# A change to a kernel

A Trainium2 kernel in raw Bass. Each change is traced through the code before it is run; then its result is given, and at the end why.

## The inputs

From the reference program:

~~~python
kernel_name = 'mk_adj_resnorm_d1_adj_r2_7becdf'
_drawn_inputs = setup_inputs
def setup_inputs(seed: int=0):
    np.random.seed(seed)
    _w = jnp.asarray
    def _rec_inputs():
        import jax
        import jax.numpy as jnp
        _gk = jax.random.key(seed)
        x = -0.0002928 + 1 * jax.random.normal(jax.random.fold_in(_gk, 1), (64, 128, 256), jnp.float32)
        _a = jax.random.bernoulli(jax.random.fold_in(_gk, 2), 0.125, (64, 128, 128))
        _a = jnp.logical_or(_a, jnp.swapaxes(_a, -1, -2))
        _a = jnp.logical_or(_a, jnp.eye(128, dtype=bool))
        adj = _a.astype(jnp.int32)
        return (x, adj)
    x, adj = _rec_inputs()
    def _L0_gnn_setup():
        import jax, jax.numpy as jnp
        import numpy as np
        L = 3
        D = 256
        B, N = (8, 512)
        EPS = 1e-05
        def layernorm(x, gamma, beta):
            mu = jnp.mean(x, axis=-1, keepdims=True)
            var = jnp.var(x, axis=-1, keepdims=True)
            return (x - mu) * jax.lax.rsqrt(var + EPS) * gamma + beta
        key = jax.random.key(seed)
        ks = jax.random.split(key, 12)
        s = 1.0 / np.sqrt(D)
        node_features = jax.random.normal(ks[0], (B, N, D), dtype=jnp.float32)
        adjacency_matrix = jax.random.randint(ks[1], (B, N, N), 0, 2, dtype=jnp.int32)
        return {'node_features': node_features, 'adjacency_matrix': adjacency_matrix, 'attn_w': jax.random.normal(ks[2], (L, 2 * D), dtype=jnp.float32) * (1.0 / np.sqrt(2 * D)), 'attn_b': jax.random.normal(ks[3], (L,), dtype=jnp.float32) * 0.01, 'W1': jax.random.normal(ks[4], (L, D, 4 * D), dtype=jnp.float32) * s, 'b1': jnp.zeros((L, 4 * D), dtype=jnp.float32), 'W2': jax.random.normal(ks[5], (L, 4 * D, D), dtype=jnp.float32) * (1.0 / np.sqrt(4 * D)), 'b2': jnp.zeros((L, D), dtype=jnp.float32), 'g1': jnp.ones((L, D), dtype=jnp.float32), 'beta1': jnp.zeros((L, D), dtype=jnp.float32), 'g2': jnp.ones((L, D), dtype=jnp.float32), 'beta2': jnp.zeros((L, D), dtype=jnp.float32)}
    _L0_gnn_all = _L0_gnn_setup()
    _L0_gnn_in = {k: v for k, v in _L0_gnn_all.items() if k in ('attn_w', 'attn_b', 'W1', 'b1', 'W2', 'b2', 'g1', 'beta1', 'g2', 'beta2')}
    del _L0_gnn_all
    return {'x': x, 'adj': adj, 'L0_gnn_attn_w': _L0_gnn_in['attn_w'], 'L0_gnn_attn_b': _L0_gnn_in['attn_b'], 'L0_gnn_W1': _L0_gnn_in['W1'], 'L0_gnn_b1': _L0_gnn_in['b1'], 'L0_gnn_W2': _L0_gnn_in['W2'], 'L0_gnn_b2': _L0_gnn_in['b2'], 'L0_gnn_g1': _L0_gnn_in['g1'], 'L0_gnn_beta1': _L0_gnn_in['beta1'], 'L0_gnn_g2': _L0_gnn_in['g2'], 'L0_gnn_beta2': _L0_gnn_in['beta2']}
def setup_inputs(seed=0):
    import zlib
    import numpy as np
    out = dict(_drawn_inputs(seed))
    spreads = {'L0_gnn_b1': (0.0, 0.1),
     'L0_gnn_b2': (0.0, 0.1),
     'L0_gnn_g1': (1.0, 0.2),
     'L0_gnn_beta1': (0.0, 0.1),
     'L0_gnn_g2': (1.0, 0.2),
     'L0_gnn_beta2': (0.0, 0.1)}
    factors = {'L0_gnn_attn_b': 64.0}
    for name, (base, spread) in spreads.items():
        noise = np.random.default_rng([zlib.crc32(name.encode()), seed]).standard_normal(out[name].shape)
        drawn = base * np.exp(spread * noise) if base else spread * noise
        out[name] = jnp.asarray(drawn.astype(out[name].dtype))
    for name, factor in factors.items():
        out[name] = (out[name] * factor).astype(out[name].dtype)
    return out
~~~

## The kernel

This version passes the check below. Parts that the changes do not touch are left out, as marked.

~~~python
from contextlib import ExitStack
import concourse.bass as bass
from concourse import mybir
ALU = mybir.AluOpType
ACT = mybir.ActivationFunctionType
F32 = mybir.dt.float32
F32R = mybir.dt.float32r
I32 = mybir.dt.int32
AX_X = mybir.AxisListType.X
P = 128
EPS = 1e-5
MASKED = 1e30
SLOPE = 0.2
def gnn_layers_resnorm_kernel(nc, x, adj, attn_w, attn_b, W1, b1, W2, b2, g1, beta1, g2, beta2, y_dram):
    B, N, D = x.shape
    L, _, F = W1.shape
    G = 4
    NG = B // G
    U = L * NG
# ... lines 20 to 23 left out
    Q = 32
    C = P // Q
    assert N == P and T == 512 and NG == 16 and KD == 2 and KF == 8
    with ExitStack() as ctx:
# ... lines 28 to 41 left out
        w1_parts = nc.dram_tensor("w1_parts", [L - 1, 2, KD * F // T, P, T], F32, kind="Internal").ap()
        w2_parts = nc.dram_tensor("w2_parts", [L - 1, 2, KF * D // T, P, T], F32, kind="Internal").ap()
        z_parts = nc.dram_tensor("z_parts", [P, GD], F32, kind="Internal").ap()
# ... lines 45 to 83 left out
        zt_raw = sb("zt_raw", [P, C, G * KD, Q])
# ... lines 85 to 92 left out
        x_input = w2_raw[:, 0:G, :].rearrange("p b d -> p (b d)")
# ... lines 94 to 110 left out
        y_in = sem("y_in")
        stored = sem("stored")
# ... lines 113 to 149 left out
        z1_blocks_done = sem("z1_blocks_done")
        z1_stored = sem("z1_stored")
        zt_in = sem("zt_in")
# ... lines 153 to 156 left out
        ht_lo_done = sem("ht_lo_done")
# ... lines 158 to 167 left out
        x_step = sem("x_step")
# ... lines 169 to 172 left out
        res3_done = sem("res3_done")
# ... lines 174 to 176 left out
        y_done = sem("y_done")
        held = sem("held")
        LAST = (L - 1) * NG
# ... lines 180 to 182 left out
        def group(u):
            return u % NG
        def layer(u):
            return u // NG
        def xg(u):
            return X[:, bass.ds(group(u) * GD, GD)]
        def xb(u, b):
            return X[:, bass.ds(group(u) * GD + b * D, D)]
        def last_b(b):
            return X[:, b * D:(b + 1) * D]
        def row(params, u):
            return params[:, bass.ds(layer(u), 1), :].rearrange("p o d -> p (o d)")
        def rows4(params, u):
            return params[:, bass.ds(layer(u), 1), :].broadcast_to([P, G, D])
        def col(params, u, c):
            return params[:, bass.ds(layer(u), 1), c]
        def flat(tile):
            return tile[:, :, :].rearrange("p a b -> p (a b)")
        def by_quarter(tile):
            return tile[:, :, :].rearrange("p n (a r) -> p n a r", a=C)
        def by_graph(ap):
            return ap.rearrange("p (b d) -> p b d", b=G)
        def need(eng, semaphore, value):
            if not isinstance(value, int) or value > 0:
                eng.wait_ge(semaphore, value)
        def hold(eng, semaphore, value):
            need(eng, semaphore, value)
            if not isinstance(value, int):
                eng.sem_inc(held, 1)
        def run_steps(eng, start, step, finish):
            start()
            step(0, close=False, raw=1, head=True)
            for l in range(L - 1):
                step(l * NG + 1, piece=(l + 1, 1, 0))
                with eng.Fori(1, PIECES) as j:
                    step(l * NG + 1 + j, piece=(l + 1, 1, j))
                with eng.Fori(0, PIECES) as j:
                    step(l * NG + 1 + PIECES + j, piece=(l + 1, 2, j))
                with eng.Fori(1 + 2 * PIECES, NG - 1) as g:
# ... lines 222 to 237 stand in the diff
            eng.tensor_tensor(by_graph(xg(u)), by_graph(xg(u)), rows4(g2_rows, u), ALU.mult).then_inc(x_step, 1)
        def shift_x(eng, u):
            hold(eng, x_step, 2 * u + 2)
            eng.tensor_tensor(by_graph(xg(u)), by_graph(xg(u)), rows4(beta2_rows, u), ALU.add).then_inc(x_step, 1)
        ctx.enter_context(nc.allow_non_contiguous_dma(reason="3072 small parameters go down the partitions, once"))
        block = ctx.enter_context(nc.Block())
        def rows_of(src):
            return src.rearrange("(o l) d -> o l d", o=1).broadcast_to([P, L, src.shape[1]])
        @block.sync
        def _(sp):
# ... lines 248 to 250 left out
            def load_adj(u):
                need(sp, blocked_done, u)
                sp.dma_start(by_graph(adj_in[:, :]),
                             adj[bass.ds(group(u) * G, G), :, :].rearrange("b i j -> i b j")
# ... lines 255 to 263 left out
            def store_piece(l, which, j):
                n = 2 * PIECES * (l - 1) + PIECES * (which - 1) + j
                parts, raw = (w1_parts, w1_raw) if which == 1 else (w2_parts, w2_raw)
                sp.wait_ge(piece_hi_done, n + 1)
                sp.dma_start(parts[l - 1, 0, bass.ds(j, 1), :, :].rearrange("o p f -> p (o f)"), piece_hi[:, :].bitcast(F32)
                             ).then_inc(piece_stored, 16)
                hold(sp, piece_lo_done, n + 1)
                sp.dma_start(parts[l - 1, 1, bass.ds(j, 1), :, :].rearrange("o p f -> p (o f)"),
                             flat(raw)[:, bass.ds(j * T, T)]).then_inc(piece_stored, 16)
# ... lines 273 to 275 left out
                    sp.wait_ge(hid_mm, KF * (l * NG - 1) + (half + 1) * KF // 2)
                    for part, tile in enumerate((w1_hi, w1_lo)):
                        sp.dma_start(tile[:, :, half * T:(half + 1) * T].bitcast(F32),
                                     w1_parts[l - 1, part, :, :, :].rearrange("(k h) p f -> h p k f", k=KD)[half]
                                     ).then_inc(w1_half_in[half], 16)
            def load_w2(l):
                sp.wait_ge(mlp_mm, 2 * l * NG)
                for part, tile in enumerate((w2_hi, w2_lo)):
# ... lines 284 to 289 stand in the diff
                hold(sp, ht_lo_done, u)
                quarters = z_parts.rearrange("(a s) (c n) -> c s a n", a=C, c=C)
                for c in range(C):
                    sp.dma_start(zt_raw[c * Q:(c + 1) * Q, :, :, :].rearrange("p a n r -> p a (n r)"),
                                 quarters[c]).then_inc(zt_in, 16)
            def spread_sj(u):
                sp.wait_ge(sj_blocks_done, u - 1)
                sp.dma_start(sj_parts, sj_blocks[:, :]).then_inc(sj_stored, 16)
                hold(sp, neg_scores_done, u)
                hold(sp, sj_stored, 16 * (u - 1))
                sp.dma_start(sj_rows[:, :].rearrange("p (a n) -> p a n", a=C),
                             sj_parts.rearrange("(o a s) r -> o a s r", o=1, a=C)[:, :, 0:G, :]
                             .rearrange("o a b r -> o a (b r)").broadcast_to([P, C, G * Q])).then_inc(sj_in, 16)
            def start():
# ... lines 304 to 313 left out
                sp.dma_start(by_graph(adj_second[:, :]), adj[G:2 * G, :, :].rearrange("b i j -> i b j")
                             ).then_inc(adj_second_in, 16)
                load_x(2, 2, x_in[2])
                sp.wait_ge(rows_in, 16 * N_ROWS)
                sp.wait_ge(w2_in, 16)
                sp.wait_ge(adj_landed, 16)
                load_adj(2)
                attn_rows(1, L, x_in[3])
                load_x(4, 4, x_in[3])
                spread_sj(2)
                sp.wait_ge(adj_landed, 32)
# ... lines 325 to 332 stand in the diff
                    load_raw(raw)
                if piece is not None and piece[0] == 1 and piece[1] == 1:
                    j = piece[2]
# ... lines 336 to 359 stand in the diff
                    load_w1_halves(last_of + 1)
                if mix:
# ... lines 362 to 367 stand in the diff
            def finish():
                for i in range(2):
                    graphs = slice(B - G + i * G // 2, B - G + (i + 1) * G // 2)
                    sp.wait_ge(last_y_done[i], G // 2)
                    sp.dma_start(y_dram[graphs, :, :].rearrange("b i d -> i b d"),
                                 by_graph(X[:, 0:GD])[:, i * G // 2:(i + 1) * G // 2, :]).then_inc(stored, 16)
                sp.wait_ge(stored, 16 * (NG + 1))
            run_steps(sp, start, step, finish)
        @block.gpsimd
        def _(pool):
            def offsets(u):
                pool.wait_ge(blocked_done, u + 1)
                hold(pool, neg_si_done, u + 1)
                for b in range(G):
                    pool.tensor_scalar(offset[:, b * N:(b + 1) * N], offset[:, b * N:(b + 1) * N], MASKED,
                                       neg_si[:, b:b + 1], ALU.mult, ALU.add).then_inc(offset_done, 1)
            def split(raw, hi, lo, n, hi_done, lo_done):
                pool.tensor_scalar(hi, raw, 1.0, 0.0, ALU.mult, ALU.add).then_inc(hi_done, 1)
                pool.wait_ge(hi_done, n + 1)
                pool.tensor_tensor(lo, raw, hi.bitcast(F32), ALU.subtract).then_inc(lo_done, 1)
# ... lines 388 to 393 left out
            def split_piece(l, which, j):
                n = 2 * PIECES * (l - 1) + PIECES * (which - 1) + j
                raw, landed = (w1_raw, w1_in) if which == 1 else (w2_raw, w2_in)
                part = flat(raw)[:, bass.ds(j * T, T)]
                pool.wait_ge(landed, 16 * l + 16)
                hold(pool, piece_stored, 32 * n)
                pool.tensor_copy(piece_hi[:, :], part).then_inc(piece_hi_done, 1)
                hold(pool, piece_hi_done, n + 1)
                pool.tensor_tensor(part.bitcast(F32R), part, piece_hi[:, :].bitcast(F32), ALU.subtract
                                   ).then_inc(piece_lo_done, 1)
            def scales(n, first, moments_done, moments, scratch, norm_step, scratch_used):
                var, rstd, nmean, shift = (scratch[:, i, :] for i in range(4))
                pool.wait_ge(moments_done, G * n + G + first)
                hold(pool, scratch_used, G * n + first)
                pool.tensor_scalar(var, moments[:, :, 1], EPS, None, ALU.add).then_inc(norm_step, 1)
# ... lines 409 to 413 left out
            def scales1(u):
                scales(u, 0, moments1_done, moments1, scratch1, norm1_step, z1_done)
            def scales2(u):
                pool.wait_ge(x_step, 2 * u + 1)
                scales(u, 1, moments2_done, moments2, scratch2, norm2_step, z2_done)
            def normalise3(u):
                n = u - LAST
                scales(n, 0, moments3_done, moments3, scratch3, norm3_step, y_done)
                hold(pool, norm3_step, 4 * n + 4)
# ... lines 423 to 428 stand in the diff
                pool.tensor_tensor(last, last, rows4(beta2_rows, U - 1), ALU.add).then_inc(last_input_done, 1)
            def normalise_last(i):
                for b in range(i * G // 2, (i + 1) * G // 2):
                    pool.tensor_scalar(last_b(b), last_b(b), scratch3[:, 1, b:b + 1], scratch3[:, 3, b:b + 1],
                                       ALU.mult, ALU.add).then_inc(last_y_done[i], 1)
            def scale_residual(u):
                hold(pool, z1_done, G * u + G)
                pool.tensor_tensor(by_graph(xg(u)), by_graph(z1[:, :]), rows4(g1_rows, u), ALU.mult
                                   ).then_inc(q_step, 1)
            def shift_residual(u):
                pool.wait_ge(c1_done, 1)
                hold(pool, q_step, 2 * u + 1)
                pool.tensor_tensor(by_graph(xg(u)), by_graph(xg(u)), rows4(c1_rows, u), ALU.add
                                   ).then_inc(q_step, 1)
            def start():
# ... lines 444 to 446 left out
                for i, free in enumerate((z2_done, x_step)):
# ... lines 448 to 452 left out
                                       pattern=[[-1, P]], channel_multiplier=1).then_inc(ident_done, 1)
                pool.wait_ge(norm_const, 1)
                offsets(0)
                split_w1()
                offsets(1)
                scales1(0)
                offsets(2)
                pool.wait_ge(rows_in, 16 * N_ROWS)
# ... lines 461 to 489 stand in the diff
                n = U - 1 - LAST
                scales(n, 0, moments3_done, moments3, scratch3, norm3_step, y_done)
                pool.wait_ge(norm3_step, 4 * n + 4)
                normalise_last(1)
            run_steps(pool, start, step, finish)
        @block.scalar
        def _(act):
            def x_high(u):
                need(act, mix_mm, 2 * u)
                need(act, x_lo_done, u)
                act.activation(x_hi[:, :], xg(u), ACT.Copy).then_inc(x_hi_done, 1)
            def softmax_numerators(u):
                act.wait_ge(neg_max_done, u + 1)
                need(act, pt_mm, u)
                need(act, row_inv_done, u)
# ... lines 505 to 508 left out
            def pt_high(u):
                act.wait_ge(pt_mm, u + 1)
                need(act, mix_mm, 2 * u)
                need(act, pt_done, u)
                act.activation(pt_hi[:, :], ps_scores[:, :], ACT.Copy).then_inc(pt_hi_done, 1)
# ... lines 514 to 517 left out
            def normalise1(u):
                act.wait_ge(norm1_step, 4 * u + 4)
                if isinstance(u, int) and u == 1:
                    act.wait_ge(zt_mm, 1)
                else:
                    need(act, z1_blocks_done, u - 1)
                need(act, q_step, 2 * u - 1)
                normalise((lambda b: z1[:, b * D:(b + 1) * D]), (lambda b: res1[:, b * D:(b + 1) * D]), scratch1,
                          z1_done)
# ... lines 527 to 537 left out
            def h_high(u):
                hold(act, zt_in, 16 * C * u)
                for k in range(KD):
                    part = zt_raw[:, :, :, :].rearrange("p a (b k) r -> p k a b r", k=KD)[:, k]
                    act.activation(part, part, ACT.Identity, bias=col(beta1_cols, u, k), scale=col(g1_cols, u, k)
                                   ).then_inc(ht_step, 1)
                act.wait_ge(hid_mm, KF * u)
                act.wait_ge(ht_lo_done, u)
                hold(act, ht_step, KD * u + KD)
                act.activation(by_quarter(ht_hi), zt_raw[:, :, :, :].rearrange("p a n r -> p n a r"), ACT.Copy
                               ).then_inc(ht_hi_done, 1)
            def gelu(u, c):
                act.wait_ge(hid_mm, KF * u + c + 1)
                if c == 0:
                    need(act, mlp_mm, 2 * u)
# ... lines 553 to 558 left out
            def start():
# ... lines 560 to 577 left out
                softmax_numerators(0)
                pt_high(0)
                act.wait_ge(x_in[1], 16)
                x_high(1)
                normalise1(0)
                softmax_numerators(1)
                act.wait_ge(cols_in, 16 * N_COLS)
                first_h_high()
# ... lines 586 to 593 stand in the diff
                        if head and c == 1:
                            act.wait_ge(x_in[2], 16)
                            x_high(2)
                        if head and c == 4:
# ... lines 598 to 614 stand in the diff
                act.wait_ge(norm3_step, 4 * (U - 1 - LAST) + 4)
                for b in range(G // 2):
                    act.activation(last_b(b), last_b(b), ACT.Identity, bias=scratch3[:, 3, b:b + 1],
                                   scale=scratch3[:, 1, b:b + 1]).then_inc(last_y_done[0], 1)
            run_steps(act, start, step, finish)
        @block.vector
        def _(dve):
            def token_dots(u, part=None, late=0):
                first_units = isinstance(u, int) and u < 4
                if part != 1:
                    dve.wait_ge(x_in[min(u, 2) if first_units else 3], 16 if first_units else 48)
                    need(dve, x_late, 16 * late)
                    need(dve, neg_si_done, u)
                if part != 0:
                    if isinstance(u, int) and u <= 2:
                        need(dve, scores_mm, u)
                    else:
                        dve.wait_ge(sj_blocks_done, u - 2)
                for n in range(G if part == 1 else 0, G if part == 0 else 2 * G):
                    b = n % G
                    weights, dot = (wi_rows, si_raw) if n < G else (wj_rows, neg_sj)
                    need(dve, dots_done, 2 * G * u + n - 1)
# ... lines 637 to 640 left out
                if not (isinstance(u, int) and u < 2):
                    dve.wait_ge(dots_done, 2 * G * u + 2 * G)
                    need(dve, sj_stored, 16 * (u - 2))
                    dve.transpose(sj_blocks[:, :], neg_sj[:, :]).then_inc(sj_blocks_done, 1)
                dve.wait_ge(dots_done, 2 * G * u + G)
                need(dve, offset_done, G * u)
                dve.tensor_scalar(neg_si[:, :], si_raw[:, :], bias_attn[:, bass.ds(layer(u), 1)], None, ALU.subtract
                                  ).then_inc(neg_si_done, 1)
            def compare(u):
                second = isinstance(u, int) and u == 1
                if second:
                    dve.wait_ge(adj_second_in, 16)
                else:
                    dve.wait_ge(adj_landed, 16 if isinstance(u, int) and u == 0 else 16 * u)
                need(dve, neg_scores_done, u)
                dve.tensor_tensor(by_graph(offset[:, :]), by_graph(adj_second[:, :] if second else adj_in[:, :]),
                                  neg_ident[:, :].unsqueeze(1).broadcast_to([P, G, N]), ALU.is_le
                                  ).then_inc(blocked_done, 1)
            def masked_scores(u):
                first = isinstance(u, int) and u < 2
# ... lines 661 to 665 left out
                need(dve, prob_done, G * u)
                if first:
                    dve.tensor_tensor(neg_scores[:, :], ps_scores[:, :], offset[:, :], ALU.add
                                      ).then_inc(neg_scores_done, 1)
                else:
                    dve.tensor_tensor(neg_scores[:, :].rearrange("p (b a r) -> p b a r", b=G, a=C),
                                      sj_rows[:, :].rearrange("p (a b r) -> p b a r", b=G, a=C),
                                      offset[:, :].rearrange("p (b a r) -> p b a r", b=G, a=C), ALU.add
                                      ).then_inc(neg_scores_done, 1)
            def leaky_minimum(u):
# ... lines 676 to 679 left out
                dve.tensor_reduce(neg_max[:, :], by_graph(neg_scores[:, :]), AX_X, ALU.min).then_inc(neg_max_done, 1)
            def invert_sums(u):
                dve.wait_ge(prob_done, G * u + G)
                need(dve, res1_done, G * u)
                dve.reciprocal(row_inv[:, :], row_sum[:, :]).then_inc(row_inv_done, 1)
            def x_low(u):
                dve.wait_ge(x_hi_done, u + 1)
                need(dve, mix_mm, 2 * u)
                dve.tensor_tensor(x_lo[:, :], xg(u), x_hi[:, :].bitcast(F32), ALU.subtract).then_inc(x_lo_done, 1)
            def pt_low(u):
                dve.wait_ge(pt_hi_done, u + 1)
                need(dve, mix_mm, 2 * u)
                dve.tensor_tensor(pt_lo[:, :], ps_scores[:, :], pt_hi[:, :].bitcast(F32), ALU.subtract
                                  ).then_inc(pt_done, 1)
            def add_mix(u, i):
                if i == 0:
                    dve.wait_ge(row_inv_done, u + 1)
                    need(dve, z1_done, G * u)
                    if not (isinstance(u, int) and u < 2):
                        dve.wait_ge(z1_stored, 16 * (u - 1))
                dve.wait_ge(mix_mm, 2 * u + i + 1)
                for b in range(i * G // 2, (i + 1) * G // 2):
                    dve.scalar_tensor_tensor(res1[:, b * D:(b + 1) * D], ps_mix[:, b // 2, (b % 2) * D:(b % 2 + 1) * D],
                                             row_inv[:, b:b + 1], xb(u, b), ALU.mult, ALU.add).then_inc(res1_done, 1)
            def statistics(n, first, src, src_done, per_src, stats, stats_done, moments_done):
                need(dve, moments_done, G * n + first)
                for b in range(G):
                    if b % (G // per_src) == 0:
                        (hold if per_src == 1 else need)(dve, src_done, per_src * n + b // (G // per_src) + 1)
                    dve.bn_stats(stats[:, b, :], src(b)).then_inc(stats_done, 1)
            def aggregate(n, first, stats, stats_done, moments, moments_done, norm_step):
                need(dve, norm_step, 4 * n + first)
                hold(dve, stats_done, G * n + G)
                for b in range(G):
                    dve.bn_aggr(moments[:, b, :], stats[:, b, :]).then_inc(moments_done, 1)
            def statistics1(u):
                statistics(u, 0, (lambda b: res1[:, b * D:(b + 1) * D]), res1_done, G, stats1, stats1_done,
                           moments1_done)
            def aggregate1(u):
                aggregate(u, 0, stats1, stats1_done, moments1, moments1_done, norm1_step)
            def z_blocks(u):
                dve.wait_ge(z1_done, G * u + G)
                dve.transpose(res1[:, :].rearrange("p (c n r) -> p c n r", c=C, n=G * KD),
                              z1[:, :].rearrange("p (n c s) -> p c n s", n=G * KD, c=C)).then_inc(z1_blocks_done, 1)
# ... lines 724 to 729 left out
            def h_low(u):
                dve.wait_ge(ht_hi_done, u + 1)
                dve.wait_ge(hid_mm, KF * u)
                dve.tensor_tensor(by_quarter(ht_lo), zt_raw[:, :, :, :].rearrange("p a n r -> p n a r"),
                                  by_quarter(ht_hi).bitcast(F32), ALU.subtract).then_inc(ht_lo_done, 1)
            def act_low(u, c):
                dve.wait_ge(act_hi_done, KF * u + c + 1)
                if c == 0:
                    need(dve, mlp_mm, 2 * u)
                dve.tensor_tensor(act_lo[:, c, :], ps_hid[c % 3][:, :], act_hi[:, c, :].bitcast(F32), ALU.subtract
                                  ).then_inc(act_lo_done, 1)
            def add_mlp(u):
                dve.wait_ge(q_step, 2 * u + 2)
                dve.wait_ge(z2_done, G * u + 1)
                for i in range(2):
                    dve.wait_ge(mlp_mm, 2 * u + i + 1)
                    dve.tensor_tensor(res2[:, i * T:(i + 1) * T], ps_mlp[:, i, :],
                                      X[:, bass.ds(group(u) * GD + i * T, T)], ALU.add).then_inc(res2_done, 1)
            def statistics2(u):
                statistics(u, 1, (lambda b: res2[:, b * D:(b + 1) * D]), res2_done, 2, stats2, stats2_done,
                           moments2_done)
            def aggregate2(u):
                aggregate(u, 1, stats2, stats2_done, moments2, moments2_done, norm2_step)
            def add_last_input(u):
                dve.wait_ge(norm2_step, 4 * u + 5)
                for b in range(G):
                    dve.scalar_tensor_tensor(res2[:, b * D:(b + 1) * D], res2[:, b * D:(b + 1) * D],
                                             scratch2[:, 2, b:b + 1], row(g2_rows, u), ALU.add, ALU.mult
                                             ).then_inc(last_scaled, 1)
                dve.wait_ge(last_input_done, 1)
                for b in range(G):
                    dve.wait_ge(last_scaled, b + 1)
                    last = dve.scalar_tensor_tensor(last_b(b), res2[:, b * D:(b + 1) * D], scratch2[:, 1, b:b + 1],
                                                    last_b(b), ALU.mult, ALU.add)
                last.then_inc(res3_done, 1)
            def add_input(u):
                n = u - LAST
                dve.wait_ge(x_step, 2 * u + 3)
                dve.wait_ge(y_in, 16 * n + 16)
                need(dve, stored, 16 * n)
                dve.tensor_tensor(y, xg(u), x_input, ALU.add).then_inc(res3_done, 1)
            def statistics3(u, src=lambda b: y[:, b * D:(b + 1) * D]):
                n = u - LAST
                statistics(n, 0, src, res3_done, 1, stats3, stats3_done, moments3_done)
            def aggregate3(u):
                aggregate(u - LAST, 0, stats3, stats3_done, moments3, moments3_done, norm3_step)
            def start():
# ... lines 777 to 785 left out
                x_low(0)
                invert_sums(0)
                pt_low(0)
                token_dots(1)
                compare(1)
                add_mix(0, 0)
                add_mix(0, 1)
                statistics1(0)
                aggregate1(0)
                masked_scores(1)
                leaky_minimum(1)
                token_dots(2)
                compare(2)
                x_low(1)
                first_h_low()
                invert_sums(1)
                pt_low(1)
                masked_scores(2)
# ... lines 804 to 811 stand in the diff
                if close:
                    add_mlp(t - 1)
                low(0)
                if head:
# ... lines 816 to 868 stand in the diff
                aggregate3(U - 1)
            run_steps(dve, start, step, finish)
        @block.tensor
        def _(pe):
            def split_product(dst, products, done=None):
                last = None
                for n, (stationary, moving) in enumerate(products):
                    last = pe.matmul(dst, stationary, moving, start=(n == 0), stop=(n == len(products) - 1))
                if done is not None:
                    last.then_inc(done, 1)
            def spread_scores(u):
                pe.wait_ge(dots_done, 2 * G * u + 2 * G)
                need(pe, pt_done, u)
# ... lines 882 to 885 left out
            def transpose_probs(u):
                pe.wait_ge(prob_done, G * u + G)
                if isinstance(u, int) and u < 2:
# ... lines 889 to 894 left out
            def mix_neighbours(u):
                pe.wait_ge(pt_done, u + 1)
                pe.wait_ge(x_lo_done, u + 1)
                if isinstance(u, int) and u == 1:
                    pe.wait_ge(ht_lo_done, 1)
                else:
                    need(pe, res1_done, G * u)
                for b in range(G):
                    tok, feat = slice(b * N, (b + 1) * N), slice(b * D, (b + 1) * D)
                    split_product(ps_mix[:, b // 2, (b % 2) * D:(b % 2 + 1) * D],
                                  [(pt_hi[:, tok], x_hi[:, feat]), (pt_hi[:, tok], x_lo[:, feat]),
                                   (pt_lo[:, tok], x_hi[:, feat])],
                                  mix_mm if b % 2 else None)
# ... lines 908 to 915 left out
            def first_product(u, c, first_of=None):
# ... lines 917 to 920 left out
                if isinstance(u, int) and u == 0 and c == 0:
                    pe.wait_ge(w1_split, 1)
                if first_of is not None and c % (KF // 2) == 0:
                    pe.wait_ge(w1_half_in[c // (KF // 2)], 32 * first_of)
                if c == 0:
                    pe.wait_ge(ht_hi_done, u + 1)
                need(pe, act_lo_done, KF * u + max(c - 2, 0))
# ... lines 928 to 935 left out
            def second_product(u, b, first_of=None):
                tok = slice(b * N, (b + 1) * N)
                dst = ps_mlp[:, b // 2, (b % 2) * D:(b % 2 + 1) * D]
                if b == 0:
                    if isinstance(u, int) and u == 0:
                        pe.wait_ge(w2_split, 1)
                    if first_of is not None:
                        pe.wait_ge(w2_parts_in, 32 * first_of)
                    need(pe, res2_done, 2 * u)
                for c in range(KF):
                    if b == 0:
                        pe.wait_ge(act_hi_done, KF * u + c + 1)
                    pe.matmul(dst, act_hi[:, c, tok], w2_hi[:, c, :], start=(c == 0), stop=False)
                    pe.matmul(dst, act_hi[:, c, tok], w2_lo[:, c, :], start=False, stop=False)
                for c in range(KF):
                    if b == 0:
                        pe.wait_ge(act_lo_done, KF * u + c + 1)
                    last = pe.matmul(dst, act_lo[:, c, tok], w2_hi[:, c, :], start=False, stop=(c == KF - 1))
                if b % 2:
                    last.then_inc(mlp_mm, 1)
            def start():
                pe.wait_ge(ident_done, 4)
                spread_scores(0)
                transpose_probs(0)
                mix_neighbours(0)
# ... lines 961 to 968 stand in the diff
                        if head and c == 0:
# ... lines 970 to 984 stand in the diff
            run_steps(pe, start, step, finish)
_INS = ['x', 'adj', 'L0_gnn_attn_w', 'L0_gnn_attn_b', 'L0_gnn_W1', 'L0_gnn_b1', 'L0_gnn_W2', 'L0_gnn_b2',
        'L0_gnn_g1', 'L0_gnn_beta1', 'L0_gnn_g2', 'L0_gnn_beta2']
_OUTS = [((64, 128, 256), 'float32')]
def kernel(**inputs):
    import numpy as _np
    import concourse.bacc as _bacc
    from concourse import mybir as _mybir
# ... lines 993 to 1006 left out
~~~

## The check

Each version is built for the chip and then run in the instruction-level simulator with its race detector on. The run must end, and the outputs must be finite and agree with the reference within bounds. A version can fail by a data race, a semaphore race, a deadlock, NaN or inf, wrong values, a read of memory that it has not written, or a refusal by the build. The simulator fills memory that was never written with NaN and refuses most reads of bytes that still belong to an earlier tile.

## Change 1, to the kernel above

~~~diff
--- before.py
+++ after.py
@@ -222,16 +222,15 @@
                     step(l * NG + g)
                 step(l * NG + NG - 1, last_of=l)
                 step(l * NG + NG, first_of=l + 1, raw=l + 2 if l + 2 < L else None)
-            step(LAST + 1)
-            step(LAST + 2, out=True)
+            step(LAST + 1, add=True)
+            step(LAST + 2, add=True, out=True)
             with eng.Fori(LAST + 3, U - 4) as t:
-                step(t, out=True, write=True)
-            step(U - 4, out=True, write=True, dots=False)
-            step(U - 3, out=True, write=True, dots=False, scores=False)
-            step(U - 2, out=True, write=True, dots=False, scores=False, mix=False)
-            step(U - 1, out=True, write=True, before_last=True, dots=False, scores=False, mix=False, ahead=False)
-            step(U, out=True, write=True, update=False, dots=False, scores=False, mix=False, mlp=False, ahead=False)
-            step(U + 1, write=True, dots=False, scores=False, mix=False, mlp=False, close=False, ahead=False)
+                step(t, add=True, out=True)
+            step(U - 4, add=True, out=True, dots=False)
+            step(U - 3, add=True, out=True, dots=False, scores=False)
+            step(U - 2, add=True, out=True, dots=False, scores=False, mix=False)
+            step(U - 1, out=True, before_last=True, dots=False, scores=False, mix=False, ahead=False)
+            step(U, out=True, tail=True, update=False, dots=False, scores=False, mix=False, mlp=False, ahead=False)
             finish()
         def scale_x(eng, u):
             hold(eng, z2_done, G * u + G + 1)
@@ -284,6 +283,8 @@
                     sp.dma_start(flat(tile).rearrange("p (j f) -> p j f", f=T).bitcast(F32),
                                  w2_parts[l - 1, part, :, :, :].rearrange("j p f -> p j f")).then_inc(w2_parts_in, 16)
             def turn_z(u):
+                if not (isinstance(u, int) and u == 1):
+                    hold(sp, zt_in, 16 * C * (u - 1))
                 sp.wait_ge(z1_blocks_done, u)
                 sp.dma_start(z_parts, res1[:, :]).then_inc(z1_stored, 16)
                 hold(sp, z1_stored, 16 * u)
@@ -325,8 +326,9 @@
                 load_adj(3)
                 spread_sj(3)
                 sp.wait_ge(adj_landed, 48)
-            def step(t, dots=True, scores=True, mix=True, mlp=True, close=True, out=False, write=False,
-                     piece=None, last_of=None, first_of=None, raw=None, update=True, before_last=False, ahead=True, head=False):
+            def step(t, dots=True, scores=True, mix=True, mlp=True, close=True, out=False,
+                     piece=None, last_of=None, first_of=None, raw=None, update=True, before_last=False, ahead=True, head=False,
+                     add=False, tail=False):
                 if dots:
                     load_adj(t + 4)
                 if raw is not None:
@@ -336,24 +338,17 @@
                     need(sp, x_late, 16 * j)
                     sp.dma_start(X[:, bass.ds(8 * GD + 2 * GD * j, 2 * GD)].rearrange("p (b d) -> p b d", b=2 * G),
                                  x[bass.ds(8 * G + 2 * G * j, 2 * G), :, :].rearrange("b i d -> i b d")).then_inc(x_late, 16)
-                if out:
-                    need(sp, res3_done, t - 2 - LAST)
+                if add or before_last:
+                    n = t - 1 - LAST
+                    if not (isinstance(n, int) and n == 0):
+                        hold(sp, res3_done, n)
+                    if not (isinstance(n, int) and n == 0):
+                        hold(sp, y_in, 16 * n)
                     sp.dma_start(by_graph(x_input),
-                                 x[bass.ds(group(t - 2) * G, G), :, :].rearrange("b i d -> i b d")).then_inc(y_in, 16)
+                                 x[bass.ds(group(t - 1) * G, G), :, :].rearrange("b i d -> i b d")).then_inc(y_in, 16)
                 if before_last:
                     sp.dma_start(by_graph(X[:, 0:GD]), x[B - G:B, :, :].rearrange("b i d -> i b d")
                                  ).then_inc(last_input_in, 16)
-                if write:
-                    u = t - 3
-                    sp.wait_ge(y_done, G * (u - LAST) + G)
-                    sp.dma_start(y_dram[bass.ds(group(u) * G, G), :, :].rearrange("b i d -> i b d"), by_graph(y)
-                                 ).then_inc(stored, 16)
-                if out:
-                    hold(sp, y_in, 16 * (t - 2 - LAST) + 16)
-                if write:
-                    hold(sp, stored, 16 * (t - 3 - LAST) + 16)
-                if piece is not None:
-                    store_piece(*piece)
                 if head:
                     turn_z(1)
                 if last_of is not None:
@@ -362,6 +357,16 @@
                     turn_z(t + 2)
                 if dots:
                     spread_sj(t + 4)
+                if piece is not None:
+                    store_piece(*piece)
+                if out:
+                    n = t - 2 - LAST
+                    if not (isinstance(n, int) and n == 0):
+                        hold(sp, stored, 16 * n)
+                    hold(sp, y_done, G * n + G)
+                    sp.dma_start(y_dram[bass.ds(group(t - 2) * G, G), :, :].rearrange("b i d -> i b d"), by_graph(y)
+                                 ).then_inc(stored, 16)
+                if dots:
                     hold(sp, adj_landed, 16 * t + 64)
                 if last_of is not None:
                     load_w2(last_of + 1)
@@ -423,6 +428,13 @@
                 for b in range(G):
                     pool.tensor_scalar(y[:, b * D:(b + 1) * D], y[:, b * D:(b + 1) * D], scratch3[:, 1, b:b + 1],
                                        scratch3[:, 3, b:b + 1], ALU.mult, ALU.add).then_inc(y_done, 1)
+            def add_input(u):
+                n = u - LAST
+                hold(pool, x_step, 2 * u + 3)
+                hold(pool, y_in, 16 * n + 16)
+                if not (isinstance(n, int) and n == 0):
+                    hold(pool, stored, 16 * n)
+                pool.tensor_tensor(y, xg(u), x_input, ALU.add).then_inc(res3_done, 1)
             def shift_last_input():
                 pool.wait_ge(last_input_in, 16)
                 last = by_graph(X[:, 0:GD])
@@ -461,29 +473,32 @@
                 pool.tensor_tensor(c1_rows[:, :, :], c1_rows[:, :, :], b2_rows[:, :, :], ALU.add).then_inc(c1_done, 1)
                 scale_residual(0)
                 split_w2()
-            def step(t, dots=True, scores=True, mix=True, mlp=True, close=True, out=False, write=False,
-                     piece=None, last_of=None, first_of=None, raw=None, update=True, before_last=False, ahead=True, head=False):
+            def step(t, dots=True, scores=True, mix=True, mlp=True, close=True, out=False,
+                     piece=None, last_of=None, first_of=None, raw=None, update=True, before_last=False, ahead=True, head=False,
+                     add=False, tail=False):
                 if head:
                     scales1(1)
                     shift_residual(0)
                     offsets(3)
                 if ahead:
                     scale_residual(t + 1)
-                if piece is not None:
-                    split_piece(*piece)
+                if mix:
+                    scales1(t + 2)
                 if ahead:
                     shift_residual(t + 1)
                 if close:
                     scales2(t - 1)
-                if mix:
-                    scales1(t + 2)
                 if out:
                     normalise3(t - 2)
+                if piece is not None:
+                    split_piece(*piece)
                 if before_last:
                     shift_last_input()
                 if close and update and not before_last:
                     scale_x(pool, t - 1)
                     shift_x(pool, t - 1)
+                if add:
+                    add_input(t - 1)
                 if dots:
                     offsets(t + 4)
             def finish():
@@ -586,8 +601,9 @@
                 pt_high(1)
                 softmax_numerators(2)
                 load_table(ACT.Gelu)
-            def step(t, dots=True, scores=True, mix=True, mlp=True, close=True, out=False, write=False,
-                     piece=None, last_of=None, first_of=None, raw=None, update=True, before_last=False, ahead=True, head=False):
+            def step(t, dots=True, scores=True, mix=True, mlp=True, close=True, out=False,
+                     piece=None, last_of=None, first_of=None, raw=None, update=True, before_last=False, ahead=True, head=False,
+                     add=False, tail=False):
                 if mlp:
                     for c in range(KF):
                         gelu(t, c)
@@ -598,17 +614,17 @@
                             normalise1(1)
                         if head and c == 5:
                             pt_high(2)
+                if mix:
+                    normalise1(t + 2)
+                if ahead:
+                    h_high(t + 1)
                 if scores:
                     softmax_numerators(t + 3)
-                if ahead:
-                    h_high(t + 1)
-                if mix:
-                    normalise1(t + 2)
-                if scores:
-                    pt_high(t + 3)
                     x_high(t + 3)
                 if close and update:
                     normalise2(t - 1)
+                if scores:
+                    pt_high(t + 3)
                 if ahead:
                     load_table(ACT.Gelu)
             def finish():
@@ -804,8 +820,9 @@
                 leaky_minimum(2)
                 compare(3)
                 token_dots(3)
-            def step(t, dots=True, scores=True, mix=True, mlp=True, close=True, out=False, write=False,
-                     piece=None, last_of=None, first_of=None, raw=None, update=True, before_last=False, ahead=True, head=False):
+            def step(t, dots=True, scores=True, mix=True, mlp=True, close=True, out=False,
+                     piece=None, last_of=None, first_of=None, raw=None, update=True, before_last=False, ahead=True, head=False,
+                     add=False, tail=False):
                 def low(c):
                     if mlp:
                         act_low(t, c)
@@ -816,53 +833,61 @@
                     add_mix(1, 0)
                     add_mix(1, 1)
                 low(1)
+                if mix and not head:
+                    add_mix(t + 2, 0)
+                    add_mix(t + 2, 1)
                 low(2)
                 if head:
                     statistics1(1)
                     aggregate1(1)
-                if close:
-                    statistics2(t - 1)
-                    aggregate2(t - 1)
+                if mix and not head:
+                    statistics1(t + 2)
                 low(3)
                 if head:
                     x_low(2)
+                if mix and not head:
+                    aggregate1(t + 2)
                 low(4)
                 if head:
                     invert_sums(2)
                     z_blocks(1)
                     pt_low(2)
+                if close:
+                    statistics2(t - 1)
                 low(5)
+                if close:
+                    aggregate2(t - 1)
+                low(6)
+                low(7)
+                if head:
+                    add_mix(2, 0)
+                    add_mix(2, 1)
+                    statistics1(2)
+                    aggregate1(2)
+                if tail:
+                    add_input(t - 2)
+                if out:
+                    statistics3(t - 2)
+                    aggregate3(t - 2)
                 if scores:
                     masked_scores(t + 3)
                     leaky_minimum(t + 3)
-                low(6)
-                low(7)
                 if mix:
-                    add_mix(t + 2, 0)
-                    add_mix(t + 2, 1)
-                    statistics1(t + 2)
-                    aggregate1(t + 2)
-                if scores:
-                    invert_sums(t + 3)
-                if out:
-                    add_input(t - 2)
-                    statistics3(t - 2)
-                    aggregate3(t - 2)
-                if ahead:
-                    h_low(t + 1)
+                    z_blocks(t + 2)
                 if dots:
                     compare(t + 4)
                     token_dots(t + 4, 0, 0 if head else piece[2] if piece is not None and piece[:2] == (1, 1) else 4)
-                if mix:
-                    z_blocks(t + 2)
-                if scores:
-                    pt_low(t + 3)
-                    x_low(t + 3)
+                if ahead:
+                    h_low(t + 1)
                 if before_last:
                     scale_x(dve, t - 1)
                     shift_x(dve, t - 1)
                 if dots:
                     token_dots(t + 4, 1)
+                if scores:
+                    x_low(t + 3)
+                    invert_sums(t + 3)
+                    pt_low(t + 3)
             def finish():
                 add_last_input(U - 1)
                 statistics3(U - 1, last_b)
@@ -961,8 +986,9 @@
                 spread_scores(1)
                 transpose_first_z()
                 transpose_probs(1)
-            def step(t, dots=True, scores=True, mix=True, mlp=True, close=True, out=False, write=False,
-                     piece=None, last_of=None, first_of=None, raw=None, update=True, before_last=False, ahead=True, head=False):
+            def step(t, dots=True, scores=True, mix=True, mlp=True, close=True, out=False,
+                     piece=None, last_of=None, first_of=None, raw=None, update=True, before_last=False, ahead=True, head=False,
+                     add=False, tail=False):
                 if mlp:
                     for c in range(KF):
                         first_product(t, c, first_of)
@@ -970,15 +996,15 @@
                             mix_neighbours(1)
                         if head and c == 1:
                             transpose_probs(2)
-                if mix:
-                    mix_neighbours(t + 2)
+                        if mix and c == (6 if head else 1):
+                            mix_neighbours(t + 2)
                 if mlp:
                     second_product(t, 0, first_of)
                     second_product(t, 1)
+                    second_product(t, 2)
                 if scores:
                     transpose_probs(t + 3)
                 if mlp:
-                    second_product(t, 2)
                     second_product(t, 3)
             def finish():
                 pass
~~~

### Trace

1. Hunks in order.
 - `run_steps`: `write` gives way to `add`/`tail`, and step U+1 goes.
 - `turn_z`: new hold on `zt_in`.
 - SP step: `x_input` load for t-1, y store for t-2, `store_piece` later.
 - Pool: new `add_input` (y, X, `x_input`, `res3_done`); `scales1` earlier, `split_piece` later.
 - Act: `normalise1`, `h_high` ahead of softmax; `pt_high` after `normalise2`.
 - DVE: `add_mix`, `statistics1`, `aggregate1` between the lows; `statistics2`, `masked_scores`, `z_blocks`, `h_low`, `x_low`, `invert_sums` moved; `add_input` only in `tail`.
 - PE: `mix_neighbours` inside the first product, `second_product(t, 2)` before `transpose_probs`.

2. Output counts. LAST = 32, U = 48. Loads of `x_input` run at t = 33..47, n = 0..14. Pool adds at t = 33..46, n = 0..13; the DVE adds n = 14 at t = 48. Stores run at t = 34..48, n = 0..14. Fifteen stores plus two in `finish` make 17, and `sp.wait_ge(stored, 16 * (NG + 1))` asks for 272. The removed step U+1 held only the fifteenth store, so the total still agrees.

3. Is y overwritten while in use? At t = 35 Pool adds n = 2 and holds `stored` at 32. Stores 0 and 1 give that, and store 1 is in SP step 35, behind `y_done` 8 from `normalise3(33)`, which Pool issues earlier in step 35. That needs `moments3_done` 8 from DVE `aggregate3(33)`, fed by `res3_done` 2, which Pool gave in step 34. The chain is acyclic, and it orders the statistics and the store before the overwrite.

4. The DVE and Pool both increment `res3_done`. Can the two meet one wait? The DVE's n = 14 waits for `stored` 224, which follows store 13, `y_done` 56, moments 13 and Pool's n = 13 increment. The increments are therefore ordered. The final one comes from `add_last_input` on the same DVE after it. SP's last wait, `res3_done` 14 at t = 47, is met by Pool alone.

5. `x_input`: load n holds `res3_done` n, so the previous add has finished reading, and `y_in` 16n, so the previous load has landed. Pool holds `y_in` 16n+16. The first load is now at t = 33, over `w2_raw`. Layer 2's pieces use that buffer at steps 17..31 at the latest. The last piece's own wait before the weights are reloaded lies in omitted lines 273 to 275. Nothing printed shows the load overtaking it, as it sits several steps later, behind step 31's `load_w1_halves` and `load_w2`. Where y lives is left out too. Pool's operands are SBUF fp32 and legal for a two-input op.

6. Does Pool's add see the finished X? `shift_x(t-1)` brings `x_step` to 2(t-1)+3, and `hold(pool, x_step, 2 * u + 3)` asks for exactly that. For u = 46 the DVE does the scale and shift at step 47 and adds at 48 with the same count. The load of the last input over X group 0 at t = 47 comes after `res3_done` 14, which covers the read of group 0 at step 33.

7. PE at a middle t, say 5: products c = 0, 1, then `mix_neighbours(7)`. It waits `pt_done` 8 and `x_lo_done` 8, from the tail of DVE step 4, and `res1_done` 28 from `add_mix(6)`. DVE step 4 ends on `pt_low(7)`, needing Act `pt_high(7)`. That is behind `normalise2(3)`, fed by Pool `scales2(3)`, fed by `aggregate2(3)` after low(5) of step 4. It also needs `transpose_probs(7)`, after `second_product(4, 2)`, which needs all lows of step 4. Softmax(7) needs `leaky_minimum(7)`, whose `masked_scores` follows those lows. No arrow goes forward to step 5.

8. `add_mix(7)` in DVE step 5 needs `row_inv_done` 8 (end of step 4), `z1_done` 28 (Act step 4), `z1_stored` 96 (`turn_z(6)`, SP step 4) and `mix_mm` 15. The first two PE products use `act_lo_done` 40, `ht_hi_done` 6 and `ht_lo_done` 6, all from step 4, so DVE low(0) and low(1) are fed. Product c = 3 needs one low, already issued before `add_mix`. `res1` is free: `z_blocks(6)` wrote it in step 4 and the store is waited for.

9. Head step 0: PE reaches `mix_neighbours(2)` after c = 6. It needs `pt_low(2)`, placed after low(4). That needs `pt_high(2)` at Act c = 5, where `hid_mm` 6 comes from PE c = 5, before the mix. low(7) needs c = 7, after the mix, and DVE adds mix 2 only after low(7). `z1_stored` 16 comes from `turn_z(1)` in SP step 0. Here too the waits resolve.

10. Pool order at t = 5: `scale_residual(6)` needs `z1_done` 28 from Act step 4. `scales1(7)` needs `aggregate1(7)` after low(3). Act `normalise1(7)` asks `q_step` 13, which `scale_residual(6)` gives (2·6+1), and `z1_blocks_done` 6. `scales2(4)` asks `x_step` 9, given by `shift_x(3)` in step 4. Moving `split_piece` behind these cannot block them; it asks for the earlier piece's stores from the previous SP step.

11. SP at t = 5: `turn_z(7)` holds `zt_in` 16·C·6, the total after `turn_z(6)`, so `z_parts` is no longer being read. It waits `z1_blocks_done` 7 and `ht_lo_done` 7. `h_low(6)` follows `compare(9)` and `token_dots(9, 0)`. These need `adj_landed` 144 and all four late X loads, all issued earlier by SP. Does `store_piece` behind it matter? Only the next Pool split waits on it in step 6.

12. `spread_sj(9)` needs `sj_blocks_done` 8 from `token_dots(9, 1)`. In DVE order that is after `masked_scores(8)`, which consumed the previous `sj_rows`, so `sj_parts` and `sj_rows` are free. The y store after it is fed by Pool's `normalise3`, which does not depend on that store.

13. At `last_of` (t = 15) SP blocks on `hid_mm` 128 before `turn_z(17)`. The products need only `turn_z(16)` via `add_mix(17)`, from the previous step. `load_w2` waits `mlp_mm` 32, after `transpose_probs(18)`, whose inputs do not need SP beyond `spread_sj(18)` of step 14.

14. PSUM: `ps_mix` is reused after `res1_done`, with bank 0 read after its own `mix_mm`. `ps_mlp` is guarded by `res2_done` at b = 0. Moving b = 2 changes no bank. Act's `x_high(t+3)` stays behind softmax, hence behind the X landing that `token_dots(t+3)` waited for. Identity before Exp is harmless: the Trainium skill's page on ScalarE activation LUTs lists cheap functions as filler in every set.

15. Weighing: each moved wait has an earlier producer, and the counts agree through the tail. The riskiest new access is Pool's write of y in `add_input`, closed by `hold(pool, stored, 16 * n)` after the store's hold on `y_done`. Residual doubt rests on the omitted placement of y and the piece waits. The forecast is a pass.

Verdict before the run: it passes the check (chance of passing: 85 in 100).

### Result

The version passed the check.

## Why change 1 passed

A near version failed with a data race:

~~~text
RaceCondition: Single-core race (core 0)
WRITE(z_parts) without proper synchronization with prior op READ(z_parts) that updates zt_in to 16, but this WRITE only waited on zt_in >= 0. Both are SDMA packets (numbered per (queue, engine) ring, over the whole run, in the order their producers registered them): prior is packets on HWDGE queue of SP (qSPDynamicHW) engines 0,1,2,3,4,5,6,7,8,9,10,11,12,13,14,15 (#21 on engine 0); current is packets on HWDGE queue of SP (qSPDynamicHW) engines 0,1,2,3,4,5,6,7,8,9,10,11,12,13,14,15 (#25 on engine 0): the two DMAs spray these bytes over their engines differently (or the simulator does not know w [cut]
[cut]
~~~

From that version to this one:

~~~diff
--- before.py
+++ after.py
@@ -284,4 +284,6 @@
                                  w2_parts[l - 1, part, :, :, :].rearrange("j p f -> p j f")).then_inc(w2_parts_in, 16)
             def turn_z(u):
+                if not (isinstance(u, int) and u == 1):
+                    hold(sp, zt_in, 16 * C * (u - 1))
                 sp.wait_ge(z1_blocks_done, u)
                 sp.dma_start(z_parts, res1[:, :]).then_inc(z1_stored, 16)
@@ -339,5 +341,6 @@
                 if add or before_last:
                     n = t - 1 - LAST
-                    need(sp, res3_done, n)
+                    if not (isinstance(n, int) and n == 0):
+                        hold(sp, res3_done, n)
                     if not (isinstance(n, int) and n == 0):
                         hold(sp, y_in, 16 * n)
~~~

The most fragile place is `z_parts`, one DRAM buffer that every `turn_z` writes and then reads with C = 4 DMAs. In the passing kernel, DVE ran `h_low(t + 1)` before `z_blocks(t + 2)`. `h_low` waits for `ht_hi_done`, which Act raises only after `hold(act, zt_in, 16 * C * u)`. So `z1_blocks_done` implied that the previous reads had landed.

The change puts `z_blocks(t + 2)` before `h_low(t + 1)`, and Act's `normalise1(t + 2)` before `h_high(t + 1)`, so that path is gone. `hold(sp, ht_lo_done, u)` stands after the write and cannot replace it. The added `hold(sp, zt_in, 16 * C * (u - 1))` does: 64 before the write of `turn_z(2)`.

The near version lacks that line. Its message names WRITE(z_parts) against a READ that updates `zt_in` to 16, with only `zt_in >= 0` waited on. The pair is likely the first quarter read of `turn_z(1)` and the write of `turn_z(2)`. The deciding rule is in the message and in the Trainium skill's DMA page: one queue does not order two DMAs that spray the shared bytes over their engines differently, and the wait to rely on is the full completion count. The other hunk, `need` to `hold` on `res3_done`, does not touch this pair.

On a chip. No chip run of this version is shown, and a pass in the simulator leaves that open.

The trace in hindsight. The forecast was right. Step 11 decided it: it read the hold as the total after `turn_z(6)`, 384 before `turn_z(7)`, so `z_parts` is free. It did not say that moving `z_blocks` and `normalise1` had removed the older protection, and step 15 ranked the write of `y` as riskiest instead.

Step 5's "Layer 2's pieces use that buffer at steps 17..31 at the latest" holds only as a loose bound: the shape `KD * F // T` gives 4 pieces per matrix, so `w1_raw` is cut at 17..20 and `w2_raw` at 21..24.

Step 5's reload wait, step 11's "Only the next Pool split waits on it" and step 15's doubt about where `y` lies rest on left-out lines. The pass shows no fault from these, for the simulator only.

To carry over. When a change moves a compute step ahead of the one that waited for a DMA's read, check whether the next DMA write to that DRAM buffer was ordered only through that step, and look for a wait on the full completion count before the write.
